# A change to a kernel

A Trainium2 kernel in raw Bass. Each change is traced through the code before it is run; then its result is given, and at the end why.

## The inputs

From the reference program:

~~~python
kernel_name = 'mk_vit_tower_d1_tok_img1024_r4_acc035'
~~~

The reference program's inputs, by name, type and shape:

~~~text
x: float32 [64, 3, 96, 96]
L0_tok_W1: float32 [768, 256]
L0_tok_b1: float32 [256]
L0_tok_W2: float32 [256, 256]
L0_tok_b2: float32 [256]
L0_attn_q_w: float32 [256, 256]
L0_attn_q_b: float32 [256]
L0_attn_k_w: float32 [256, 256]
L0_attn_k_b: float32 [256]
L0_attn_v_w: float32 [256, 256]
L0_attn_v_b: float32 [256]
L0_attn_o_w: float32 [256, 256]
L0_attn_o_b: float32 [256]
L0_ffn_task_ids: int32 [4]
L0_ffn_gw1: float32 [256, 512]
L0_ffn_gb1: float32 [512]
L0_ffn_gw2: float32 [512, 8]
L0_ffn_gb2: float32 [8]
L0_ffn_We1: float32 [8, 256, 512]
L0_ffn_be1: float32 [8, 512]
L0_ffn_We2: float32 [8, 512, 256]
L0_ffn_be2: float32 [8, 256]
L0_ffn_Ws1: float32 [256, 512]
L0_ffn_bs1: float32 [512]
L0_ffn_Ws2: float32 [512, 256]
L0_ffn_bs2: float32 [256]
~~~

## The kernel

This version passes the check below. Parts that the changes do not touch are left out, as marked.

~~~python
import concourse.bass as bass
from concourse import mybir
from contextlib import ExitStack
F32 = mybir.dt.float32
BF16 = mybir.dt.bfloat16
I32 = mybir.dt.int32
U32 = mybir.dt.uint32
ALU = mybir.AluOpType
ACT = mybir.ActivationFunctionType
AX = mybir.AxisListType
ds = bass.ds
P = 128
IMAGES, SEQ = 64, 36
D = 256
CD = D // P
KP = 768 // P
H, DH = 16, 16
HC = H // CD
HID = 512
CH = HID // P
E = 8
T = IMAGES * SEQ
NG = 3 * SEQ
GROUPS = -(-IMAGES // 3)
NL = T - (GROUPS - 1) * NG
ROW = D + 2
REGION = T + P
DUMMY = E * REGION
TILES = 2 * T // P + E - 1
EPS = 1e-5
QUART = 4
C_ID = 0
C_MASK = C_ID + P
C_HEAD = C_MASK + NG
C_TRI = C_HEAD + HC
C_IOTA = C_TRI + P
C_BASE = C_IOTA + E
C_LT = C_BASE + E
C_J = C_LT + E * E
C_TOK = C_J + TILES * E
C_PADT = C_TOK + GROUPS
C_VALID = C_PADT + 1
C_N = C_VALID + 1
CHOOSE = 4
ROUTE = 17
VGAP = P - DH
class Group:
    def __init__(self, turns, turn, r, count):
        self.turns, self.turn, self.r = turns, turn, r
        self.g = turn * turns + r
        self.par = r % 2
        known = isinstance(self.g, int)
        self.exists = not known or 0 <= self.g < count
        self.n = NL if known and self.g == GROUPS - 1 else NG
    def is_number(self, g):
        return isinstance(self.g, int) and self.g == g
    def use(self, slots):
        return self.turn * (self.turns // slots) + self.r // slots + 1
def wait(engine, semaphore, value):
    if isinstance(value, int) and value <= 0:
        return
    engine.wait_ge(semaphore, value)
def wait_alone(engine, semaphore, value):
    if isinstance(value, int) and value <= 0:
        return
    engine.wait_ge(semaphore, value)
    if not isinstance(value, int):
        engine.nop(nofuse=True)
def pipeline(engine, step, depth, count=GROUPS, turns=2):
    start = -(-(depth + 2) // turns) * turns
    stop = (count - 1) // turns * turns
    def run(turn, u):
        step(lambda s: Group(turns, turn + (u - s) // turns, (u - s) % turns, count))
    for t in range(start):
        run(t // turns, t % turns)
    with engine.Fori(start // turns, stop // turns) as turn:
        for u in range(turns):
            run(turn, u)
    for t in range(stop, count + depth):
        run(t // turns, t % turns)
def spread(ap, shape):
    return ap.unsqueeze(1).broadcast_to(shape)
def spread_in(ap, shape):
    return ap.unsqueeze(2).broadcast_to(shape)
def vit_kernel(nc, a):
    ctx = ExitStack()
    with ctx:
        def sb(name, shape, dt=F32):
            return ctx.enter_context(nc.sbuf_tensor(name, shape, dt))
        def sem(name):
            return ctx.enter_context(nc.semaphore(name))
        const = sb("const", [P, C_N])
# ... lines 93 to 109 left out
        gb1c, bs1c = cols[:, 3 * CD:3 * CD + CH], cols[:, 3 * CD + CH:3 * CD + 2 * CH]
        gb2c = cols[0:E, 3 * CD + 2 * CH:]
        rows = sb("rows", [P, 4 * D])
        b2r, vbr, obr, bs2r = (rows[:, i * D:(i + 1) * D] for i in range(4))
        we1 = sb("we1", [P, E * CD * HID])
        resid = sb("resid", [P, GROUPS * D])
        routed = sb("routed", [P, GROUPS * D])
        xn2t_all = sb("xn2t_all", [P, CD, T])
        expo = sb("expo", [P, 1])
        warm = sb("warm", [P, 1])
        arena = sb("arena", [P, E * CH * D + E * HID + E * D])
        we2 = arena[:, 0:E * CH * D]
        be1r = arena[:, E * CH * D:E * CH * D + E * HID]
# ... lines 123 to 136 left out
        def pair(*shape):
            return [piece(*shape), piece(*shape)]
# ... lines 139 to 160 left out
        xn2 = sb("xn2", [P, D])
        gh = [wqk[:, i, 0:CH * NG].rearrange("p (c n) -> p c n", c=CH) for i in range(2)]
        logit_t = [sb(f"logit_t{i}", [E, NG]) for i in range(2)]
        at_ = [E * CH * D]
        def batch(*shape):
            n = GROUPS
            for d in shape:
                n *= d
            v = arena[:, at_[0]:at_[0] + n]
            at_[0] += n
            if len(shape) == 1:
                return v.rearrange("p (g e) -> p g e", g=GROUPS)
            return v.rearrange("p (g k e) -> p g k e", g=GROUPS, k=shape[0])
        logit, order = sb("logit", [P, E]), sb("order", [P, E])
        whose = sb("whose", [P, E], U32)
        top, chosen = batch(E), batch(E)
        before = [batch(E) for i in range(2)]
        place_of, num, den = batch(E), batch(E), batch(E)
        topf, hot, hot_place = batch(2), batch(2, E), batch(2, E)
        gsum = batch(1)
        assert at_[0] <= E * CH * D + E * HID
        slot_f = sb("slot_f", [P, GROUPS * 2])
        gates = sb("gates", [P, GROUPS, 2])
        count_all = sb("count_all", [P, E])
        slot_i = [sb(f"slot_i{i}", [P, 2], U32) for i in range(2)]
        sent = [[sb(f"sent{k}{i}", [P, ROW]) for i in range(2)] for k in range(2)]
        pad = sb("pad", [P, ROW])
        tf = tokw[0:1, 0:8 * E + 5 * TILES * E]
        counts, ntile, start_t, end_t = (tf[:, i * E:(i + 1) * E] for i in range(4))
        wt = tf[:, 4 * E:5 * E]
        tb = [tf[:, 8 * E + i * TILES * E:8 * E + (i + 1) * TILES * E].rearrange("p (j e) -> p j e", e=E)
              for i in range(5)]
# ... lines 193 to 195 left out
        lt_tmp = sb("lt_tmp", [1, E * E])
        left = [0]
        def late(*shape):
            n = shape[0] * (shape[1] if len(shape) > 1 else 1)
            v = routed[:, left[0]:left[0] + n]
            left[0] += n
            assert left[0] <= GROUPS * D
            return v if len(shape) == 1 else v.rearrange("p (c n) -> p c n", c=shape[0])
        xe = [late(ROW) for i in range(4)]
        xe_t = [late(CD, P) for i in range(2)]
        epre = late(HID)
        ehid = [late(HID) for i in range(2)]
        ehid_t = [late(CH, P) for i in range(2)]
        ey = late(D)
        eout = [late(D) for i in range(2)]
        etok = [sb(f"etok{i}", [P, 1], U32) for i in range(4)]
        egate = [sb(f"egate{i}", [P, 1]) for i in range(4)]
        bank = [ctx.enter_context(nc.psum_tensor(f"bank{i}", [P, 512], F32)) for i in range(8)]
        def view(b, c, n):
            return bank[b][:, 0:c * NG].rearrange("p (c n) -> p c n", n=NG)[:, :, 0:n]
        S = {name: sem(name) for name in """
            const_in w1_in w2_in wqk_in wv_in wo_in cols_in rows_in gw1_in gw2_in ws1_in ws2_in we1_in late_in
            patch0_in patch1_in prep_dve prep_steps v_zeroed pool_steps
            emb_done pre_done tanh_done silu_done tok_done ln1_stat ln1_rstd ln1_done base_done t1_done xnt_ready
            qk_done v_done q_ready k_ready km_ready v_ready score_done smax_done diff_done exp_done pt_done
            probt_ready pv_done rsum_done rt_done rt_ready attt_ready o_done x1_done ln2_stat ln2_rstd ln2_done
            t3_done xn2t_ready routed_ready
            gh_done gelu_done logit_done logit_out logitt_done choose route htanh_done rank_done
            scatter0 scatter1 sent_steps sent_ready totals_done table_steps tabled pad_set pads_in padacc_in
            sh_done shgelu_done so_done acc_ready acc_in
            xe0_in xe1_in xe2_in xe3_in xet_done xet_ready meta_done eh_done epre_done egelu_done eht_done eht_ready
            ey_done eyb_done eout_ready ey_steps added out_done
        """.split()}
        block = ctx.enter_context(nc.Block())
        @block.sync
        def _(sp):
            def load(dst, src, s, n=16):
                sp.dma_start(dst, src).then_inc(S[s], 16)
            load(w1, a["w1"], "w1_in")
            def load_patch(G):
                if not G.exists:
                    return
                wait(sp, S["emb_done"], G.g - 1)
                if G.n == NG:
                    src = a["patch"][ds(G.g * P, P), :]
                else:
                    src = a["patch_last"]
                dst = patch[G.par][:, :, 0:G.n]
                sp.dma_start(dst, src.rearrange("p (k n) -> p k n", k=KP)).then_inc(S[f"patch{G.par}_in"], 16)
            load_patch(Group(2, 0, 0, GROUPS))
            load(cols[:], a["cols"], "cols_in")
# ... lines 247 to 253 left out
            def step(at):
                G = at(0)
                if isinstance(G.g, int) and G.g < 2:
                    return
                load_patch(G)
# ... lines 259 to 263 left out
            load(we1[:], a["we1"], "we1_in")
            sp.wait_ge(S["pv_done"], GROUPS)
            sp.wait_ge(S["rt_done"], GROUPS)
            load(we2, a["we2"], "late_in")
            sp.wait_ge(S["pad_set"], 1)
            sp.dma_start(a["slots"][DUMMY:DUMMY + P, :], pad[:]).then_inc(S["pads_in"], 16)
            sp.dma_start(a["acc"][T:T + P, :], pad[:, 0:D]).then_inc(S["acc_in"], 16)
            sp.wait_ge(S["tabled"], 1)
            for e in range(E):
                c = sp.value_load(count_i[0:1, e:e + 1], min_val=0, max_val=T)
                sp.dma_start(a["slots"][ds(c + e * REGION, P), :], pad[:]).then_inc(S["pads_in"], 16)
            sp.wait_ge(S["tabled"], 1)
            sp.wait_ge(S["sent_ready"], 1)
            load(be1r, a["be1"].broadcast_to([P, E * HID]), "late_in")
            load(be2r, a["be2"].broadcast_to([P, E * D]), "late_in")
            sp.wait_ge(S["pads_in"], 16 * (E + 1))
            sp.wait_ge(S["scatter0"], 16 * 2 * (GROUPS // 2))
            sp.wait_ge(S["scatter1"], 16 * 2 * (GROUPS // 2))
            def tile_load(j, u):
                r = sp.value_load(table[0:1, ds(j, 1)], min_val=0, max_val=DUMMY)
                wait(sp, S["xet_done"], j - 3)
                wait(sp, S["meta_done"], j - 3)
                sp.dma_start(xe[u], a["slots"][ds(r, P), :]).then_inc(S[f"xe{u}_in"], 16)
            for j in range(4):
                tile_load(j, j)
# ... lines 289 to 291 left out
            for j in range(TILES // 4 * 4, TILES):
                tile_load(j, j % 4)
            sp.wait_ge(S["added"], 16 * TILES)
        @block.tensor
        def _(pe):
# ... lines 297 to 318 left out
            def norm1_t(G):
                n = G.n
                if G.is_number(0):
                    pe.wait_ge(S["const_in"], 16)
                pe.wait_ge(S["ln1_done"], G.g + 1)
                for c in range(CD):
                    last = nc.tensor.transpose(bank[4][:, c * NG:c * NG + n], xn[0:n, c * P:(c + 1) * P],
                                               ident[0:n, 0:n])
                last.then_inc(S["t1_done"], 1)
            def project_qk(b, first, n):
                for c in range(CD):
                    m = first + c
                    for k in range(CD):
                        last = mm(bank[b][:, c * NG:c * NG + n], wqk[:, k, m * P:(m + 1) * P], xn_t[:, k, 0:n],
                                  start=k == 0, stop=k == CD - 1)
                last.then_inc(S["qk_done"], 1)
            def qkv(new, mid):
                G = new
                n = G.n
                if G.is_number(0):
                    for s in "wqk_in wv_in".split():
                        pe.wait_ge(S[s], 16)
                pe.wait_ge(S["xnt_ready"], G.g + 1)
                wait(pe, S["k_ready"], G.g)
                wait(pe, S["xn2t_ready"], G.g - 1)
                project_qk(6, CD, n)
                if mid.exists:
                    sums_t(mid)
                for k in range(CD):
                    last = mm(bank[5][0:n, 0:D], xn_t[:, k, 0:n], wv[:, k, :], start=k == 0, stop=k == CD - 1)
                last.then_inc(S["v_done"], 1)
                wait(pe, S["probt_ready"], G.g * 4)
                project_qk(0, 0, n)
# ... lines 352 to 362 left out
            def probs_t(G, j):
                n = G.n
                pe.wait_ge(S["exp_done"], G.g * 4 + j + 1)
                for i in range(QUART):
                    last = nc.tensor.transpose(bank[j][0:n, i * NG:i * NG + n], prob[0:n, j * QUART + i, 0:n],
                                               ident[0:n, 0:n])
                last.then_inc(S["pt_done"], 1)
            def values(G, j):
                n = G.n
                pe.wait_ge(S["v_ready"], G.g + 1)
                wait(pe, S["attt_ready"], G.g)
                c = j * QUART // HC
                pe.wait_ge(S["probt_ready"], G.g * 4 + j + 1)
                for h in range(j * QUART, (j + 1) * QUART):
                    at = VGAP + h * P - DH * (h % HC)
                    last = mm(bank[7][:, c * NG:c * NG + n], v_wide[G.par][0:n, at:at + P], prob_t[0:n, h, 0:n],
                              start=h % HC == 0, stop=h % HC == HC - 1)
                if h == H - 1:
                    last.then_inc(S["pv_done"], 1)
# ... lines 382 to 402 left out
            def norm2_t(G):
                n = G.n
                pe.wait_ge(S["ln2_done"], G.g + 1)
                for c in range(CD):
                    last = nc.tensor.transpose(bank[6][:, c * NG:c * NG + n], xn2[0:n, c * P:(c + 1) * P],
                                               ident[0:n, 0:n])
                last.then_inc(S["t3_done"], 1)
            def step_a(at):
# ... lines 411 to 420 left out
                    probs_t(mid, 0)
                    probs_t(mid, 1)
                    probs_t(mid, 2)
                    values(mid, 0)
                    probs_t(mid, 3)
                    values(mid, 1)
                if new.exists:
                    norm1_t(new)
                if old.exists:
                    norm2_t(old)
                if mid.exists:
                    values(mid, 2)
                    values(mid, 3)
                if new.exists:
                    qkv(new, mid)
                elif mid.exists:
                    sums_t(mid)
            pipeline(pe, step_a, 2)
            def route_hidden(G):
                n = G.n
                wait(pe, S["gelu_done"], G.g - 1)
                for m in range(CH):
                    for k in range(CD):
                        last = mm(bank[G.par][:, m * NG:m * NG + n], gw1[:, k, m * P:(m + 1) * P],
                                  xn2t_all[:, k, ds(G.g * NG, n)], start=k == 0, stop=k == CD - 1)
                last.then_inc(S["gh_done"], 1)
            def route_logits(G):
                n = G.n
                pe.wait_ge(S["gelu_done"], G.g + 1)
                wait(pe, S["logit_out"], G.g - 1)
                for c in range(CH):
                    last = mm(bank[2 + G.par][0:E, 0:n], gw2[:, c, :], gh[G.par][:, c, 0:n], start=c == 0,
                              stop=c == CH - 1)
                last.then_inc(S["logit_done"], 1)
            def logits_t(G):
                n = G.n
                wait(pe, S["choose"], (G.g - 2) * CHOOSE + 1)
                wait_alone(pe, S["logit_out"], G.g + 1)
                nc.tensor.transpose(bank[4 + G.par][0:n, 0:E], logit_t[G.par][:, 0:n], ident[0:E, 0:E]).then_inc(
                    S["logitt_done"], 1)
            def step_b(at):
                new, mid, old = at(0), at(1), at(2)
                if new.exists:
                    route_hidden(new)
                if mid.exists:
                    route_logits(mid)
                if old.exists:
                    logits_t(old)
            pe.wait_ge(S["gw1_in"], 16)
            pe.wait_ge(S["gw2_in"], 16)
            pe.wait_ge(S["xn2t_ready"], GROUPS)
            pe.wait_ge(S["probt_ready"], 4 * GROUPS)
            pipeline(pe, step_b, 2)
            def rank():
                pe.wait_ge(S["route"], 11)
                ranks = bank[6][0:NG, 0:GROUPS * E]
                mm(ranks, tri[0:NG, 0:NG], chosen[0:NG].rearrange("p g e -> p (g e)"), start=True, stop=False)
                mm(ranks, ones[0:NG, 0:NG], before[1][0:NG].rearrange("p g e -> p (g e)"), start=False,
                   stop=True).then_inc(S["rank_done"], 1)
                mm(bank[7][0:1, 0:E], ones[0:NG, 0:1], count_all[0:NG, :], start=True, stop=True).then_inc(
                    S["totals_done"], 1)
            def shared_hidden(G):
                n = G.n
                wait(pe, S["shgelu_done"], G.g - 1)
                for m in range(CH):
                    for k in range(CD):
                        last = mm(bank[G.par][:, m * NG:m * NG + n], ws1[:, k, m * P:(m + 1) * P],
                                  xn2t_all[:, k, ds(G.g * NG, n)], start=k == 0, stop=k == CD - 1)
                last.then_inc(S["sh_done"], 1)
            def shared_out(G):
                n = G.n
                if G.is_number(0):
                    pe.wait_ge(S["choose"], CHOOSE * GROUPS)
                pe.wait_ge(S["shgelu_done"], G.g + 1)
                wait(pe, S["acc_ready"], G.g - 1)
# ... lines 496 to 499 left out
            def step_c(at):
                if at(0).exists:
                    shared_hidden(at(0))
                if at(1).exists:
                    shared_out(at(1))
                if at(0).is_number(2):
                    rank()
# ... lines 507 to 515 left out
            def expert_of(G):
                return pe.value_load(table[0:1, ds(G.g + TILES, 1)], min_val=0, max_val=E - 1)
            def rows_t(G):
                u4 = G.r
                wait(pe, S["xet_ready"], G.g - 1)
                pe.wait_ge(S[f"xe{u4}_in"], 16 * G.use(4))
                for c in range(CD):
                    last = nc.tensor.transpose(bank[G.par][:, c * P:(c + 1) * P], xe[u4][:, c * P:(c + 1) * P],
                                               ident[:, :])
                last.then_inc(S["xet_done"], 1)
            def up(G):
                e = expert_of(G)
                pe.wait_ge(S["xet_ready"], G.g + 1)
                wait(pe, S["epre_done"], G.g - 1)
                for k in range(CD):
                    last = mm(bank[2 + G.par][:, :], xe_t[G.par][:, k, :], we1[:, ds(e * (CD * HID) + k * HID, HID)],
                              start=k == 0, stop=k == CD - 1)
                last.then_inc(S["eh_done"], 1)
            def hidden_t(G):
                pe.wait_ge(S["egelu_done"], G.g + 1)
                wait(pe, S["eht_ready"], G.g - 1)
                for c in range(CH):
                    last = nc.tensor.transpose(bank[4 + G.par][:, c * P:(c + 1) * P], ehid[G.par][:, c * P:(c + 1) * P],
                                               ident[:, :])
                last.then_inc(S["eht_done"], 1)
            def down(G):
                e = expert_of(G)
                pe.wait_ge(S["eht_ready"], G.g + 1)
                wait(pe, S["ey_steps"], (G.g - 2) * 2 + 1)
                for c in range(CH):
                    last = mm(bank[6 + G.par][:, 0:D], ehid_t[G.par][:, c, :], we2[:, ds(e * (CH * D) + c * D, D)],
                              start=c == 0, stop=c == CH - 1)
                last.then_inc(S["ey_done"], 1)
            def step_d(at):
                if at(1).exists:
                    up(at(1))
                if at(0).exists:
                    rows_t(at(0))
                if at(3).exists:
                    down(at(3))
                if at(2).exists:
                    hidden_t(at(2))
            pipeline(pe, step_d, 3, TILES, 4)
        @block.scalar
        def _(act):
            def act_tanh(G):
                wait(act, S["silu_done"], G.g)
                act.wait_ge(S["pre_done"], G.g + 1)
                nc.scalar.activation(tanh_h[:, :, 0:G.n], pre[:, :, 0:G.n], ACT.Tanh, scale=0.5).then_inc(
                    S["tanh_done"], 1)
            def act_rt(G):
                act.wait_ge(S["rt_done"], G.g + 1)
                nc.scalar.copy(rsum_t[:, :, 0:G.n], view(4, 2 * CD, G.n)[:, CD:, :]).then_inc(S["rt_ready"], 1)
            def act_exp(G, j):
                n = G.n
                act.wait_ge(S["diff_done"], G.g * 4 + j + 1)
                wait(act, S["pt_done"], (G.g - 1) * 4 + j + 1)
                wait(act, S["rsum_done"], (G.g - 1) * 3 + 1)
                nc.scalar.activation(prob[0:n, j * QUART:(j + 1) * QUART, 0:n], diff[j % 2][0:n, :, 0:n], ACT.Exp,
                                     scale=DH ** -0.5).then_inc(S["exp_done"], 1)
            def act_probt(G, j):
                n = G.n
                act.wait_ge(S["pt_done"], G.g * 4 + j + 1)
                wait(act, S["pv_done"], G.g)
                nc.scalar.copy(prob_t[0:n, j * QUART:(j + 1) * QUART, 0:n], view(j, QUART, n)[0:n]).then_inc(
                    S["probt_ready"], 1)
            def act_xnt(G):
                act.wait_ge(S["t1_done"], G.g + 1)
                nc.scalar.copy(xn_t[:, :, 0:G.n], view(4, CD, G.n)).then_inc(S["xnt_ready"], 1)
            def act_xn2t(G):
                act.wait_ge(S["t3_done"], G.g + 1)
                nc.scalar.copy(xn2t_all[:, :, ds(G.g * NG, G.n)], view(6, CD, G.n)).then_inc(S["xn2t_ready"], 1)
            def act_qk(G, i, dst, b):
                n = G.n
                act.wait_ge(S["qk_done"], G.g * 2 + i + 1)
                for c in range(CD):
                    m = (1 - i) * CD + c
                    last = nc.scalar.activation(dst[:, c, 0:n], bank[b][:, c * NG:c * NG + n], ACT.Identity,
                                                bias=qkbc[:, m:m + 1])
                last.then_inc(S["q_ready" if i else "k_ready"], 1)
            def step_a(at):
# ... lines 597 to 617 left out
                if new.exists:
                    act_qk(new, 1, q_t[new.par], 0)
            act.wait_ge(S["cols_in"], 16)
            nc.scalar.activation(warm[:], cols[:, 0:1], ACT.Tanh)
            pipeline(act, step_a, 2)
            def act_gelu(G):
                n = G.n
                act.wait_ge(S["gh_done"], G.g + 1)
                wait(act, S["logit_done"], G.g - 1)
                for m in range(CH):
                    last = nc.scalar.activation(gh[G.par][:, m, 0:n], bank[G.par][:, m * NG:m * NG + n], ACT.Gelu,
                                                bias=gb1c[:, m:m + 1])
                last.then_inc(S["gelu_done"], 1)
            def step_b(at):
                if at(0).exists:
                    act_gelu(at(0))
            pipeline(act, step_b, 2)
            act.wait_ge(S["route"], 10)
            nc.scalar.activation(num[0:NG], num[0:NG], ACT.Tanh, scale=0.5).then_inc(S["htanh_done"], 1)
            def act_shared(G):
                n = G.n
                act.wait_ge(S["sh_done"], G.g + 1)
                act.wait_ge(S["logit_done"], GROUPS)
                wait(act, S["so_done"], G.g - 1)
                for m in range(CH):
                    last = nc.scalar.activation(gh[G.par][:, m, 0:n], bank[G.par][:, m * NG:m * NG + n],
                                                ACT.Gelu_apprx_tanh, bias=bs1c[:, m:m + 1])
                last.then_inc(S["shgelu_done"], 1)
            def acc_store(G):
                act.wait_ge(S["acc_ready"], G.g + 1)
                act.dma_start(a["acc"][ds(G.g * NG, G.n), :], resid[0:G.n, ds(G.g * D, D)]).then_inc(S["acc_in"], 16)
            def step_c(at):
                if at(0).exists:
                    act_shared(at(0))
                if at(2).exists:
                    acc_store(at(2))
            pipeline(act, step_c, 2)
            def act_rows(G):
                act.wait_ge(S["xet_done"], G.g + 1)
                nc.scalar.copy(xe_t[G.par][:, :, :], bank[G.par][:, 0:D].rearrange("p (c n) -> p c n", c=CD)).then_inc(
                    S["xet_ready"], 1)
            def act_egelu(G):
                act.wait_ge(S["epre_done"], G.g + 1)
                wait(act, S["eht_done"], G.g - 1)
                nc.scalar.activation(ehid[G.par][:, :], epre[:, :], ACT.Gelu_apprx_tanh).then_inc(S["egelu_done"], 1)
            def step_d(at):
                if at(0).exists:
                    act_rows(at(0))
                if at(1).exists:
                    act_egelu(at(1))
            pipeline(act, step_d, 3, TILES, 4)
        @block.vector
        def _(dve):
            V = nc.vector
# ... lines 672 to 677 left out
            def dve_pre(G):
                n = G.n
                dve.wait_ge(S["emb_done"], G.g + 1)
                wait(dve, S["silu_done"], G.g)
                for m in range(CD):
                    last = V.tensor_scalar(pre[:, m, 0:n], bank[4][:, m * NG:m * NG + n], b1c[:, m:m + 1], None,
                                           ALU.add)
                last.then_inc(S["pre_done"], 1)
            def dve_silu(G):
                n = G.n
                dve.wait_ge(S["tanh_done"], G.g + 1)
                wait(dve, S["tok_done"], G.g)
                V.scalar_tensor_tensor(out=silu[:, :, 0:n], in0=tanh_h[:, :, 0:n], scalar=1.0, in1=pre[:, :, 0:n],
                                       op0=ALU.add, op1=ALU.mult).then_inc(S["silu_done"], 1)
            def largest(G, j):
                n = G.n
                dve.wait_ge(S["score_done"], G.g * 4 + j + 1)
                wait(dve, S["diff_done"], (G.g - 1) * 4 + j + 1)
                V.reduce_max(smax[0:n, j * QUART:(j + 1) * QUART], view(j, QUART, n)[0:n], AX.X).then_inc(
                    S["smax_done"], 1)
            def below(G, j):
                n = G.n
                dve.wait_ge(S["smax_done"], G.g * 4 + j + 1)
                wait(dve, S["exp_done"], G.g * 4 + j - 1)
                V.tensor_tensor(diff[j % 2][0:n, :, 0:n], view(j, QUART, n)[0:n],
                                spread_in(smax[0:n, j * QUART:(j + 1) * QUART], [n, QUART, n]),
                                ALU.subtract).then_inc(S["diff_done"], 1)
# ... lines 705 to 713 left out
            def dve_norm1(G):
                n = G.n
                dve.wait_ge(S["ln1_rstd"], G.g * 2 + 2)
                wait(dve, S["t1_done"], G.g)
                V.tensor_scalar(xn[0:n, :], tok[0:n, :], mv[0:n, 0, 0:1], rstd[0:n, 0, :], ALU.subtract,
                                ALU.mult).then_inc(S["ln1_done"], 1)
# ... lines 720 to 729 left out
            def dve_norm2(G):
                n = G.n
                dve.wait_ge(S["ln2_rstd"], G.g * 2 + 2)
                wait(dve, S["t3_done"], G.g)
                wait(dve, S["routed_ready"], G.g)
                V.tensor_scalar(xn2[0:n, :], resid[0:n, ds(G.g * D, D)], mv[0:n, 1, 0:1], rstd[0:n, 1, :],
                                ALU.subtract, ALU.mult).then_inc(S["ln2_done"], 1)
# ... lines 737 to 746 left out
            def dve_attention(G):
                n = G.n
                dve.wait_ge(S["pv_done"], G.g + 1)
                dve.wait_ge(S["rt_ready"], G.g + 1)
                wait(dve, S["o_done"], G.g)
                V.tensor_tensor(att_t[:, :, 0:n], view(7, CD, n), rsum_t[:, :, 0:n], ALU.mult).then_inc(
                    S["attt_ready"], 1)
            def dve_values(G):
                n = G.n
                dve.wait_ge(S["v_done"], G.g + 1)
                dst = v_wide[G.par][0:n, VGAP:].rearrange("p (h d) -> p h d", d=P)[:, :, 0:DH]
                V.tensor_tensor(dst, bank[5][0:n, 0:D].rearrange("p (h d) -> p h d", d=DH),
                                vbr[0:n, :].rearrange("p (h d) -> p h d", d=DH), ALU.add).then_inc(S["v_ready"], 1)
# ... lines 760 to 793 left out
            def dve_logits(G):
                wait(dve, S["logitt_done"], G.g - 1)
                dve.wait_ge(S["logit_done"], G.g + 1)
                V.tensor_scalar(logit_t[G.par][:, 0:G.n], bank[2 + G.par][0:E, 0:G.n], gb2c, None, ALU.add).then_inc(
                    S["logit_out"], 1)
            def choose(G):
                n = G.n
                r = S["choose"]
                dve.wait_ge(S["logitt_done"], G.g + 1)
                V.tensor_copy(logit[0:n, :], bank[4 + G.par][0:n, 0:E]).then_inc(r, 1)
                wait_alone(dve, r, G.g * CHOOSE + 1)
                V.max(order[0:n, :], logit[0:n, :]).then_inc(r, 1)
                wait_alone(dve, r, G.g * CHOOSE + 2)
                V.max_index(whose[0:n, :], order[0:n, :], logit[0:n, :]).then_inc(r, 1)
                V.tensor_copy(of_group(top, E, G), order[0:n, :])
                dve.wait_ge(r, G.g * CHOOSE + 3)
                V.tensor_copy(of_group(topf, 2, G), whose[0:n, 0:2]).then_inc(r, 1)
            def of_group(x, width, G):
                return x[0:G.n].rearrange("p g e -> p (g e)")[:, ds(G.g * width, width)]
            def step_b(at):
                if at(1).exists:
                    dve_logits(at(1))
                if at(2).exists:
                    choose(at(2))
            dve.wait_ge(S["pv_done"], GROUPS)
            V.memset(top[:, GROUPS - 1, :], 0.0)
            V.memset(topf[:, GROUPS - 1, :], 0.0).then_inc(S["prep_dve"], 1)
            dve.wait_ge(S["prep_dve"], 2)
            pipeline(dve, step_b, 2)
            def dve_shared(G):
                n = G.n
                r = resid[0:n, ds(G.g * D, D)]
                dve.wait_ge(S["so_done"], G.g + 1)
                V.tensor_tensor(r, bank[4 + G.par][0:n, 0:D], r, ALU.add).then_inc(S["acc_ready"], 1)
            rt = S["route"]
            nth = [0]
            def after(instruction):
                nth[0] += 1
                instruction.then_inc(rt, 1)
                dve.wait_ge(rt, nth[0])
            dve.wait_ge(S["choose"], CHOOSE * GROUPS)
            a2 = lambda x: x[0:NG]
            four = [NG, GROUPS, 2, E]
# ... lines 837 to 841 left out
            V.memset(before[0][:, 0:1, :], 0.0)
            after(V.tensor_copy(a2(before[0])[:, 1:, :], a2(chosen)[:, 0:GROUPS - 1, :]))
            for i in range(5):
                old, new, by = a2(before[i % 2]), a2(before[(i + 1) % 2]), 1 << i
                V.tensor_copy(new[:, 0:by, :], old[:, 0:by, :])
                after(V.tensor_tensor(new[:, by:, :], old[:, by:, :], old[:, 0:GROUPS - by, :], ALU.add))
            after(V.tensor_tensor(a2(num), a2(top), a2(top)[:, :, 0:1].broadcast_to([NG, GROUPS, E]), ALU.subtract))
            after(V.tensor_tensor(count_all[0:NG, :], a2(before[1])[:, GROUPS - 1, :], a2(chosen)[:, GROUPS - 1, :],
                                  ALU.add))
            dve.wait_ge(S["htanh_done"], 1)
            after(V.tensor_scalar(a2(den), a2(num), -1.0, 1.0, ALU.mult, ALU.add))
            after(V.reciprocal(a2(den), a2(den)))
            after(V.scalar_tensor_tensor(out=a2(num).rearrange("p g e -> p (g e)"),
                                         in0=a2(num).rearrange("p g e -> p (g e)"), scalar=1.0,
                                         in1=a2(den).rearrange("p g e -> p (g e)"), op0=ALU.add, op1=ALU.mult))
            after(V.reduce_sum(a2(gsum).rearrange("p g e -> p (g e)"), a2(num), AX.X))
            after(V.reciprocal(a2(gsum), a2(gsum)))
            after(V.tensor_tensor(gates[0:NG], a2(num)[:, :, 0:2], a2(gsum).broadcast_to([NG, GROUPS, 2]), ALU.mult))
            assert nth[0] == ROUTE, nth[0]
            dve.wait_ge(S["routed_ready"], GROUPS)
            dve.wait_ge(S["pool_steps"], GROUPS)
            for g in range(2):
                dve_shared(Group(2, 0, g, GROUPS))
            dve.wait_ge(S["rank_done"], 1)
# ... lines 866 to 871 left out
            def then(instruction):
                done[0] += 1
                instruction.then_inc(st, 1)
                dve.wait_ge(st, done[0])
            def by_expert(x):
                return spread(x, [1, TILES, E])
# ... lines 878 to 892 left out
            def table_rest():
                jv = const[0:1, C_J:C_J + TILES * E].rearrange("p (j e) -> p j e", e=E)
                then(V.tensor_tensor(tb[0], jv, by_expert(start_t), ALU.is_ge))
                then(V.tensor_tensor(tb[1], jv, by_expert(end_t), ALU.is_lt))
                then(V.tensor_tensor(tb[0], tb[0], tb[1], ALU.mult))
                then(V.scalar_tensor_tensor(out=tb[2], in0=jv, scalar=float(P), in1=by_expert(wt), op0=ALU.mult,
                                            op1=ALU.add))
            def table_sums():
                then(V.tensor_tensor(tb[3], tb[0], tb[2], ALU.mult))
                then(V.tensor_tensor(tb[4], tb[0], by_expert(const[0:1, C_IOTA:C_IOTA + E]), ALU.mult))
                then(V.reduce_sum(table_f[:, 0:TILES], tb[3], AX.X))
                then(V.reduce_sum(table_f[:, TILES:2 * TILES], tb[4], AX.X))
            def table_idle():
                then(V.reduce_sum(table_f[:, 2 * TILES:], tb[0], AX.X))
                then(V.tensor_scalar(table_f[:, 2 * TILES:], table_f[:, 2 * TILES:], -float(DUMMY), float(DUMMY),
                                     ALU.mult, ALU.add))
                then(V.tensor_tensor(table_f[:, 0:TILES], table_f[:, 0:TILES], table_f[:, 2 * TILES:], ALU.add))
                V.tensor_copy(table[:, :], table_f[:, 0:2 * TILES]).then_inc(S["tabled"], 1)
            def build(G):
                n = G.n
                st = S["sent_steps"]
                wait(dve, S[f"scatter{G.par}"], (G.use(2) - 1) * 32)
                for k in range(2):
                    out = sent[k][G.par]
                    V.tensor_copy(out[0:n, 0:D], routed[0:n, ds(G.g * D, D)])
                    V.tensor_copy(out[0:n, D:D + 1], const[0:n, ds(G.g + C_TOK, 1)])
                    V.tensor_copy(out[0:n, D + 1:D + 2],
                                  gates[0:n].rearrange("p g k -> p (g k)")[:, ds(G.g * 2 + k, 1)])
                V.tensor_copy(slot_i[G.par][0:n, :], slot_f[0:n, ds(G.g * 2, 2)]).then_inc(S["sent_ready"], 1)
            def step_c(at):
                if at(1).exists and not (at(1).is_number(0) or at(1).is_number(1)):
                    dve_shared(at(1))
                if at(0).exists:
                    build(at(0))
                for g, table_part in enumerate((table_first, table_rest, table_sums, table_idle)):
                    if at(0).is_number(g + 2):
                        table_part()
            pipeline(dve, step_c, 3)
            def expert_of(G):
                return dve.value_load(table[0:1, ds(G.g + TILES, 1)], min_val=0, max_val=E - 1)
            def dve_epre(G):
                e = expert_of(G)
                dve.wait_ge(S["eh_done"], G.g + 1)
                wait(dve, S["egelu_done"], G.g)
                V.tensor_tensor(epre[:, :], bank[2 + G.par][:, :], be1r[:, ds(e * HID, HID)], ALU.add).then_inc(
                    S["epre_done"], 1)
            def dve_eht(G):
                dve.wait_ge(S["eht_done"], G.g + 1)
                V.tensor_copy(ehid_t[G.par][:, :, :],
                              bank[4 + G.par][:, :].rearrange("p (c n) -> p c n", c=CH)).then_inc(S["eht_ready"], 1)
            def dve_meta(G):
                dve.wait_ge(S[f"xe{G.r}_in"], 16 * G.use(4))
                wait(dve, S["added"], (G.g - 3) * 16)
                V.tensor_copy(etok[G.r][:, :], xe[G.r][:, D:D + 1])
                V.tensor_copy(egate[G.r][:, :], xe[G.r][:, D + 1:D + 2]).then_inc(S["meta_done"], 1)
            def dve_ey(G):
                e = expert_of(G)
                dve.wait_ge(S["ey_done"], G.g + 1)
                dve.wait_ge(S["meta_done"], G.g + 1)
                V.tensor_tensor(ey[:, :], bank[6 + G.par][:, 0:D], be2r[:, ds(e * D, D)], ALU.add).then_inc(
                    S["ey_steps"], 1)
                wait(dve, S["added"], (G.g - 1) * 16)
                dve.wait_ge(S["ey_steps"], G.g * 2 + 1)
                V.tensor_scalar(eout[G.par][:, :], ey[:, :], egate[G.r][:, :], None, ALU.mult).then_inc(
                    S["ey_steps"], 1)
            def step_d(at):
                if at(3).exists:
                    dve_eht(at(3))
                if at(1).exists:
                    dve_epre(at(1))
                    dve_meta(at(1))
                if at(3).exists:
                    dve_ey(at(3))
            dve.wait_ge(S["late_in"], 48)
            pipeline(dve, step_d, 3, TILES, 4)
        @block.gpsimd
        def _(pool):
            G_ = nc.gpsimd
            G_.memset(expo[:], -0.5)
            G_.memset(v_wide[0], 0.0)
            G_.memset(v_wide[1], 0.0).then_inc(S["v_zeroed"], 1)
            G_.memset(pad[:], 0.0).then_inc(S["prep_steps"], 1)
            pool.wait_ge(S["const_in"], 16)
            pool.wait_ge(S["prep_steps"], 1)
            G_.tensor_copy(pad[:, D:D + 1], const[:, C_PADT:C_PADT + 1]).then_inc(S["pad_set"], 1)
            pool.wait_ge(S["rows_in"], 16)
            def pool_rstd(G, i, stat_sem, steps, rstd_sem):
                n = G.n
                wait_alone(pool, S[stat_sem], (G.g + 1) * steps)
                G_.tensor_scalar(rstd[0:n, i, :], mv[0:n, i, 1:2], EPS, None, ALU.add).then_inc(S[rstd_sem], 1)
                pool.wait_ge(S[rstd_sem], G.g * 2 + 1)
                G_.tensor_tensor(rstd[0:n, i, :], rstd[0:n, i, :], expo[0:n, :], ALU.pow).then_inc(S[rstd_sem], 1)
            def pool_base(G):
                n = G.n
                G_.tensor_tensor(resid[0:n, ds(G.g * D, D)], tok[0:n, :], obr[0:n, :], ALU.add).then_inc(
                    S["base_done"], 1)
            def pool_keep(G):
                n = G.n
                r = resid[0:n, ds(G.g * D, D)]
                wait_alone(pool, S["ln2_done"], G.g + 1)
                G_.tensor_copy(routed[0:n, ds(G.g * D, D)], xn2[0:n, :]).then_inc(S["routed_ready"], 1)
                G_.tensor_tensor(r, r, bs2r[0:n, :], ALU.add).then_inc(S["pool_steps"], 1)
            def pool_keys(G):
                n = G.n
                pool.wait_ge(S["k_ready"], G.g + 1)
                for c in range(CD):
                    last = G_.tensor_tensor(km[G.par][:, c * HC:(c + 1) * HC, 0:n],
                                            spread(k_t[:, c, 0:n], [P, HC, n]),
                                            spread_in(const[:, C_HEAD:C_HEAD + HC], [P, HC, n]), ALU.mult)
                    last.then_inc(S["km_ready"], 1)
# ... lines 1003 to 1014 left out
            pipeline(pool, step_a, 2)
            def send(G):
                n = G.n
                wait_alone(pool, S["sent_ready"], G.g + 1)
                for k in range(2):
                    G_.indirect_dma_start(
                        out=a["slots"], out_offset=bass.IndirectOffsetOnAxis(ap=slot_i[G.par][0:n, k:k + 1], axis=0),
                        in_=sent[k][G.par][0:n, :], in_offset=None).then_inc(S[f"scatter{G.par}"], 16)
            def step_c(at):
                if at(0).exists:
                    send(at(0))
            pipeline(pool, step_c, 1)
            def add_rows(G):
                pool.wait_ge(S["ey_steps"], (G.g + 1) * 2)
                wait_alone(pool, S["added"], G.g * 16)
                G_.indirect_dma_start(
                    out=a["acc"], out_offset=bass.IndirectOffsetOnAxis(ap=etok[G.r][:, 0:1], axis=0),
                    in_=eout[G.par][:, :], in_offset=None, compute_op=ALU.add).then_inc(S["added"], 16)
            def step_d(at):
                if at(3).exists:
                    add_rows(at(3))
            pool.wait_ge(S["acc_in"], 16 * (GROUPS + 1))
            pipeline(pool, step_d, 3, TILES, 4)
            pool.wait_ge(S["added"], 16 * TILES)
def constants():
    import numpy as np
# ... lines 1041 to 1057 left out
def kernel(**inputs):
# ... lines 1059 to 1062 left out
    C, G, PS = 3, 6, 16
    def chunks(w):
        return np.ascontiguousarray(w.reshape(-1, P, w.shape[-1]).transpose(1, 0, 2))
# ... lines 1066 to 1092 left out
    a = {k[3:]: nc.dram_tensor(k, v.shape, F32, kind="ExternalInput").ap() for k, v in arrays.items()}
    a["slots"] = nc.dram_tensor("slots", [DUMMY + P, ROW], F32, kind="Internal").ap()
    a["acc"] = nc.dram_tensor("out_acc", [T + P, D], F32, kind="ExternalOutput").ap()
# ... lines 1096 to 1099 left out
~~~

## The check

Each version is built for the chip and then run in the instruction-level simulator with its race detector on. The run must end, and the outputs must be finite and agree with the reference within bounds. A version can fail by a data race, a semaphore race, a deadlock, NaN or inf, wrong values, a read of memory that it has not written, or a refusal by the build. The simulator fills memory that was never written with NaN and refuses most reads of bytes that still belong to an earlier tile.

## Change 1, to the kernel above

~~~diff
--- before.py
+++ after.py
@@ -23,7 +23,7 @@
 NG = 3 * SEQ
 GROUPS = -(-IMAGES // 3)
 NL = T - (GROUPS - 1) * NG
-ROW = D + 2
+ROW = D + 1 + E
 REGION = T + P
 DUMMY = E * REGION
 TILES = 2 * T // P + E - 1
@@ -41,8 +41,9 @@
 C_PADT = C_TOK + GROUPS
 C_VALID = C_PADT + 1
 C_N = C_VALID + 1
-CHOOSE = 4
-ROUTE = 17
+CHOOSE = 5
+ROUTE = 16
+SENDS = 4
 VGAP = P - DH
 class Group:
     def __init__(self, turns, turn, r, count):
@@ -113,7 +114,7 @@
         b2r, vbr, obr, bs2r = (rows[:, i * D:(i + 1) * D] for i in range(4))
         we1 = sb("we1", [P, E * CD * HID])
         resid = sb("resid", [P, GROUPS * D])
-        routed = sb("routed", [P, GROUPS * D])
+        routed = sb("routed", [P, GROUPS * ROW])
         xn2t_all = sb("xn2t_all", [P, CD, T])
         expo = sb("expo", [P, 1])
         warm = sb("warm", [P, 1])
@@ -173,17 +174,16 @@
             return v.rearrange("p (g k e) -> p g k e", g=GROUPS, k=shape[0])
         logit, order = sb("logit", [P, E]), sb("order", [P, E])
         whose = sb("whose", [P, E], U32)
-        top, chosen = batch(E), batch(E)
+        chosen = batch(E)
         before = [batch(E) for i in range(2)]
         place_of, num, den = batch(E), batch(E), batch(E)
         topf, hot, hot_place = batch(2), batch(2, E), batch(2, E)
         gsum = batch(1)
         assert at_[0] <= E * CH * D + E * HID
         slot_f = sb("slot_f", [P, GROUPS * 2])
-        gates = sb("gates", [P, GROUPS, 2])
         count_all = sb("count_all", [P, E])
-        slot_i = [sb(f"slot_i{i}", [P, 2], U32) for i in range(2)]
-        sent = [[sb(f"sent{k}{i}", [P, ROW]) for i in range(2)] for k in range(2)]
+        slot_now = [sb(f"slot_now{i}", [P, 2], U32) for i in range(SENDS)]
+        sent = [sb(f"sent{i}", [P, ROW]) for i in range(SENDS)]
         pad = sb("pad", [P, ROW])
         tf = tokw[0:1, 0:8 * E + 5 * TILES * E]
         counts, ntile, start_t, end_t = (tf[:, i * E:(i + 1) * E] for i in range(4))
@@ -199,7 +199,7 @@
             n = shape[0] * (shape[1] if len(shape) > 1 else 1)
             v = routed[:, left[0]:left[0] + n]
             left[0] += n
-            assert left[0] <= GROUPS * D
+            assert left[0] <= GROUPS * ROW
             return v if len(shape) == 1 else v.rearrange("p (c n) -> p c n", c=shape[0])
         xe = [late(ROW) for i in range(4)]
         xe_t = [late(CD, P) for i in range(2)]
@@ -221,7 +221,7 @@
             probt_ready pv_done rsum_done rt_done rt_ready attt_ready o_done x1_done ln2_stat ln2_rstd ln2_done
             t3_done xn2t_ready routed_ready
             gh_done gelu_done logit_done logit_out logitt_done choose route htanh_done rank_done
-            scatter0 scatter1 sent_steps sent_ready totals_done table_steps tabled pad_set pads_in padacc_in
+            scatter0 scatter1 scatter2 scatter3 sent_steps sent_ready totals_done table_steps tabled pad_set pads_in padacc_in
             sh_done shgelu_done so_done acc_ready acc_in
             xe0_in xe1_in xe2_in xe3_in xet_done xet_ready meta_done eh_done epre_done egelu_done eht_done eht_ready
             ey_done eyb_done eout_ready ey_steps added out_done
@@ -277,8 +277,8 @@
             load(be1r, a["be1"].broadcast_to([P, E * HID]), "late_in")
             load(be2r, a["be2"].broadcast_to([P, E * D]), "late_in")
             sp.wait_ge(S["pads_in"], 16 * (E + 1))
-            sp.wait_ge(S["scatter0"], 16 * 2 * (GROUPS // 2))
-            sp.wait_ge(S["scatter1"], 16 * 2 * (GROUPS // 2))
+            for i in range(SENDS):
+                sp.wait_ge(S[f"scatter{i}"], 16 * 2 * len(range(i, GROUPS, SENDS)))
             def tile_load(j, u):
                 r = sp.value_load(table[0:1, ds(j, 1)], min_val=0, max_val=DUMMY)
                 wait(sp, S["xet_done"], j - 3)
@@ -424,12 +424,12 @@
                     values(mid, 0)
                     probs_t(mid, 3)
                     values(mid, 1)
+                    values(mid, 2)
                 if new.exists:
                     norm1_t(new)
                 if old.exists:
                     norm2_t(old)
                 if mid.exists:
-                    values(mid, 2)
                     values(mid, 3)
                 if new.exists:
                     qkv(new, mid)
@@ -472,7 +472,7 @@
             pe.wait_ge(S["probt_ready"], 4 * GROUPS)
             pipeline(pe, step_b, 2)
             def rank():
-                pe.wait_ge(S["route"], 11)
+                pe.wait_ge(S["route"], 10)
                 ranks = bank[6][0:NG, 0:GROUPS * E]
                 mm(ranks, tri[0:NG, 0:NG], chosen[0:NG].rearrange("p g e -> p (g e)"), start=True, stop=False)
                 mm(ranks, ones[0:NG, 0:NG], before[1][0:NG].rearrange("p g e -> p (g e)"), start=False,
@@ -632,7 +632,7 @@
                 if at(0).exists:
                     act_gelu(at(0))
             pipeline(act, step_b, 2)
-            act.wait_ge(S["route"], 10)
+            act.wait_ge(S["choose"], CHOOSE * GROUPS)
             nc.scalar.activation(num[0:NG], num[0:NG], ACT.Tanh, scale=0.5).then_inc(S["htanh_done"], 1)
             def act_shared(G):
                 n = G.n
@@ -805,8 +805,8 @@
                 V.max(order[0:n, :], logit[0:n, :]).then_inc(r, 1)
                 wait_alone(dve, r, G.g * CHOOSE + 2)
                 V.max_index(whose[0:n, :], order[0:n, :], logit[0:n, :]).then_inc(r, 1)
-                V.tensor_copy(of_group(top, E, G), order[0:n, :])
-                dve.wait_ge(r, G.g * CHOOSE + 3)
+                V.tensor_scalar(of_group(num, E, G), logit[0:n, :], order[0:n, 0:1], None, ALU.subtract).then_inc(r, 1)
+                dve.wait_ge(r, G.g * CHOOSE + 4)
                 V.tensor_copy(of_group(topf, 2, G), whose[0:n, 0:2]).then_inc(r, 1)
             def of_group(x, width, G):
                 return x[0:G.n].rearrange("p g e -> p (g e)")[:, ds(G.g * width, width)]
@@ -816,7 +816,7 @@
                 if at(2).exists:
                     choose(at(2))
             dve.wait_ge(S["pv_done"], GROUPS)
-            V.memset(top[:, GROUPS - 1, :], 0.0)
+            V.memset(num[:, GROUPS - 1, :], 0.0)
             V.memset(topf[:, GROUPS - 1, :], 0.0).then_inc(S["prep_dve"], 1)
             dve.wait_ge(S["prep_dve"], 2)
             pipeline(dve, step_b, 2)
@@ -845,7 +845,6 @@
                 old, new, by = a2(before[i % 2]), a2(before[(i + 1) % 2]), 1 << i
                 V.tensor_copy(new[:, 0:by, :], old[:, 0:by, :])
                 after(V.tensor_tensor(new[:, by:, :], old[:, by:, :], old[:, 0:GROUPS - by, :], ALU.add))
-            after(V.tensor_tensor(a2(num), a2(top), a2(top)[:, :, 0:1].broadcast_to([NG, GROUPS, E]), ALU.subtract))
             after(V.tensor_tensor(count_all[0:NG, :], a2(before[1])[:, GROUPS - 1, :], a2(chosen)[:, GROUPS - 1, :],
                                   ALU.add))
             dve.wait_ge(S["htanh_done"], 1)
@@ -856,7 +855,9 @@
                                          in1=a2(den).rearrange("p g e -> p (g e)"), op0=ALU.add, op1=ALU.mult))
             after(V.reduce_sum(a2(gsum).rearrange("p g e -> p (g e)"), a2(num), AX.X))
             after(V.reciprocal(a2(gsum), a2(gsum)))
-            after(V.tensor_tensor(gates[0:NG], a2(num)[:, :, 0:2], a2(gsum).broadcast_to([NG, GROUPS, 2]), ALU.mult))
+            rows_out = routed[0:NG, :].rearrange("p (g r) -> p g r", g=GROUPS)
+            V.tensor_copy(rows_out[:, :, D:D + 1], const[0:NG, C_TOK:C_TOK + GROUPS].unsqueeze(2))
+            after(V.tensor_tensor(rows_out[:, :, D + 1:], a2(num), a2(gsum).broadcast_to([NG, GROUPS, E]), ALU.mult))
             assert nth[0] == ROUTE, nth[0]
             dve.wait_ge(S["routed_ready"], GROUPS)
             dve.wait_ge(S["pool_steps"], GROUPS)
@@ -910,24 +911,18 @@
                 V.tensor_copy(table[:, :], table_f[:, 0:2 * TILES]).then_inc(S["tabled"], 1)
             def build(G):
                 n = G.n
-                st = S["sent_steps"]
-                wait(dve, S[f"scatter{G.par}"], (G.use(2) - 1) * 32)
-                for k in range(2):
-                    out = sent[k][G.par]
-                    V.tensor_copy(out[0:n, 0:D], routed[0:n, ds(G.g * D, D)])
-                    V.tensor_copy(out[0:n, D:D + 1], const[0:n, ds(G.g + C_TOK, 1)])
-                    V.tensor_copy(out[0:n, D + 1:D + 2],
-                                  gates[0:n].rearrange("p g k -> p (g k)")[:, ds(G.g * 2 + k, 1)])
-                V.tensor_copy(slot_i[G.par][0:n, :], slot_f[0:n, ds(G.g * 2, 2)]).then_inc(S["sent_ready"], 1)
+                wait(dve, S[f"scatter{G.r}"], (G.use(SENDS) - 1) * 32)
+                V.tensor_copy(sent[G.r][0:n, :], routed[0:n, ds(G.g * ROW, ROW)])
+                V.tensor_copy(slot_now[G.r][0:n, :], slot_f[0:n, ds(G.g * 2, 2)]).then_inc(S["sent_ready"], 1)
             def step_c(at):
-                if at(1).exists and not (at(1).is_number(0) or at(1).is_number(1)):
-                    dve_shared(at(1))
+                if at(3).exists and not (at(3).is_number(0) or at(3).is_number(1)):
+                    dve_shared(at(3))
                 if at(0).exists:
                     build(at(0))
                 for g, table_part in enumerate((table_first, table_rest, table_sums, table_idle)):
-                    if at(0).is_number(g + 2):
+                    if at(3).is_number(g + 1):
                         table_part()
-            pipeline(dve, step_c, 3)
+            pipeline(dve, step_c, 6, GROUPS, SENDS)
             def expert_of(G):
                 return dve.value_load(table[0:1, ds(G.g + TILES, 1)], min_val=0, max_val=E - 1)
             def dve_epre(G):
@@ -936,15 +931,14 @@
                 wait(dve, S["egelu_done"], G.g)
                 V.tensor_tensor(epre[:, :], bank[2 + G.par][:, :], be1r[:, ds(e * HID, HID)], ALU.add).then_inc(
                     S["epre_done"], 1)
+                dve.wait_ge(S[f"xe{G.r}_in"], 16 * G.use(4))
+                wait(dve, S["added"], (G.g - 3) * 16)
+                V.tensor_copy(etok[G.r][:, :], xe[G.r][:, D:D + 1])
+                V.tensor_copy(egate[G.r][:, :], xe[G.r][:, ds(e + (D + 1), 1)]).then_inc(S["meta_done"], 1)
             def dve_eht(G):
                 dve.wait_ge(S["eht_done"], G.g + 1)
                 V.tensor_copy(ehid_t[G.par][:, :, :],
                               bank[4 + G.par][:, :].rearrange("p (c n) -> p c n", c=CH)).then_inc(S["eht_ready"], 1)
-            def dve_meta(G):
-                dve.wait_ge(S[f"xe{G.r}_in"], 16 * G.use(4))
-                wait(dve, S["added"], (G.g - 3) * 16)
-                V.tensor_copy(etok[G.r][:, :], xe[G.r][:, D:D + 1])
-                V.tensor_copy(egate[G.r][:, :], xe[G.r][:, D + 1:D + 2]).then_inc(S["meta_done"], 1)
             def dve_ey(G):
                 e = expert_of(G)
                 dve.wait_ge(S["ey_done"], G.g + 1)
@@ -960,7 +954,6 @@
                     dve_eht(at(3))
                 if at(1).exists:
                     dve_epre(at(1))
-                    dve_meta(at(1))
                 if at(3).exists:
                     dve_ey(at(3))
             dve.wait_ge(S["late_in"], 48)
@@ -990,7 +983,7 @@
                 n = G.n
                 r = resid[0:n, ds(G.g * D, D)]
                 wait_alone(pool, S["ln2_done"], G.g + 1)
-                G_.tensor_copy(routed[0:n, ds(G.g * D, D)], xn2[0:n, :]).then_inc(S["routed_ready"], 1)
+                G_.tensor_copy(routed[0:n, ds(G.g * ROW, D)], xn2[0:n, :]).then_inc(S["routed_ready"], 1)
                 G_.tensor_tensor(r, r, bs2r[0:n, :], ALU.add).then_inc(S["pool_steps"], 1)
             def pool_keys(G):
                 n = G.n
@@ -1018,12 +1011,13 @@
                 wait_alone(pool, S["sent_ready"], G.g + 1)
                 for k in range(2):
                     G_.indirect_dma_start(
-                        out=a["slots"], out_offset=bass.IndirectOffsetOnAxis(ap=slot_i[G.par][0:n, k:k + 1], axis=0),
-                        in_=sent[k][G.par][0:n, :], in_offset=None).then_inc(S[f"scatter{G.par}"], 16)
+                        out=a["slots"],
+                        out_offset=bass.IndirectOffsetOnAxis(ap=slot_now[G.r][0:n, k:k + 1], axis=0),
+                        in_=sent[G.r][0:n, :], in_offset=None).then_inc(S[f"scatter{G.r}"], 16)
             def step_c(at):
                 if at(0).exists:
                     send(at(0))
-            pipeline(pool, step_c, 1)
+            pipeline(pool, step_c, 1, GROUPS, SENDS)
             def add_rows(G):
                 pool.wait_ge(S["ey_steps"], (G.g + 1) * 2)
                 wait_alone(pool, S["added"], G.g * 16)
~~~

### Trace

1. The hunks, in order.
 - ROW 258 → 265, CHOOSE 4 → 5, ROUTE 17 → 16, new SENDS = 4.
 - `routed` grows from 22·256 to 22·265 floats. `top` and `gates` go, so the arena batch offsets shift.
 - `slot_now` ×4 and `sent` ×4 replace `slot_i` ×2 and `sent` 2×2. The late limit becomes GROUPS·ROW. Semaphores scatter2 and scatter3 are added.
 - SP waits on four scatter semaphores.
 - PE: `values(mid, 2)` moves above `norm1_t`/`norm2_t`; `rank` waits for route 10.
 - ACT: the tanh on `num` waits on `choose` instead of `route`.
 - DVE: `choose` writes `num`; `num` is memset; the route chain loses a subtract; tokens and gates go into `routed`; `build`, `step_c` and its pipeline change; `dve_meta` folds into `dve_epre`.
 - Pool: `pool_keep` uses the ROW stride; `send` uses four slots.

2. Space and views. `routed` adds 198 floats (792 B), `sent` 112 B, `pad` 28 B, and `gates` gives back 176 B, so growth is small. Late pieces: 4·265 + 512 + 512 + 1024 + 1024 + 256 + 512 = 4900 floats, against 5830. The arena batch shrinks by 176 floats. The semaphore list is below the 256 on the core, of which some are reserved.

3. `choose` by hand, G = 0. The copy brings 1, `max` 2, `max_index` 3, the new `tensor_scalar` 4, `topf` 5. `tensor_scalar` reads `logit` (wait 1) and the pointer scalar `order[0:n, 0:1]` (the wait for 2 comes after `max`). `whose` is read after 4, which needs `max_index` as well. For G = 1, `V.max` runs after 6, so the old `order` reads are done. The new operand is a [n,1] fp32 scalar in SBUF, a form the Trainium skill's VectorE page allows. PE's `(G.g - 2) * CHOOSE + 1` still names the logit copy. At G = 21 the total is 110 = CHOOSE·GROUPS.

4. Is the meaning kept? `num` was sorted logits minus the first; it is now unsorted logits minus the maximum. tanh(x/2), then (1+t)/(1−t), gives exp(x), and the sum over 8 experts does not depend on order. So entry e is the softmax weight of expert e, and the chosen experts' weights equal the former first two sorted entries. Arguments are at most 0, so the denominator is at least 1. Rows 36..107 of group 21 hold zeros from the memset, giving exp 1: finite.

5. Who orders ACT's tanh on `num`? `act.wait_ge(S["choose"], CHOOSE * GROUPS)` is met only when the last `topf` copy completes, after every `num` write. The memset was waited for with `dve.wait_ge(S["prep_dve"], 2)`. DVE next touches `num` after `htanh_done`. In the printed lines no route instruction writes `num` before that. Lines 837 to 841 are left out.

6. Route numbering. ACT's old wait of 10 named the subtract, and 11 named `count_all`. With the subtract gone, `count_all` is 10, which is what `rank` waits for, and the chain stands at 16 where the assert checks it. Both ranking operands come earlier in the chain.

7. Could the moved arena views overwrite phase A data? Before `choose(0)` only two memsets write: `num` group 21 at offsets 872–879 and `topf` at 1098–1099 of the batch area. They follow `pv_done` 22. `choose(0)` needs `logitt_done`, which follows PE's `xn2t_ready` 22 and `probt_ready` 88. Which piece sits under those few floats is in left-out lines; nothing printed shows a late reader there.

8. `routed` rows. `pool_keep` fills columns g·265..+255; the token copy fills 256; the gates fill 257..264. The token copy lies ahead of the gate instruction that `after` waits for, the same shape as the copy pairs in the `before` loop. `routed_ready` 22 is awaited before `build`. For group 21 `build` reads 36 rows, all written. Every one of 265 columns therefore has a writer.

9. The DVE pipeline with depth 6, 22 groups, 4 turns: start = 8, stop = 20, loop turns 2..4, tail t = 20..27. `at(3)` equals 1, 2, 3, 4 at t = 4..7, all in the static prologue, so the four table parts run once, in order. `dve_shared` through `at(3)` covers 2..21 at t = 5..24, with r%2 equal to the group's parity. In the loop, t = 8..19 gives `at(3)` = 5..16, all existing.

10. Scatter slots. `build(4)`: use = 2, so it waits for scatter0 ≥ 32, the two DMAs of group 0. `build(20)` waits for 160. Pool: start 4, stop 20, sends 0..21. Totals are 6, 6, 5, 5 groups, matching `len(range(i, GROUPS, SENDS))`. Each `sent` and `slot_now` therefore has its own semaphore and is drained before reuse; a full count means landed data, as the Trainium skill's DMA page says.

11. Does the later table or shared step close a cycle? `build(4)` needs only Pool, which needs `sent_ready`. `table_first` is left out in its body; `rank` on PE runs at t = 2 after `shared_out(1)`, which DVE's two early `dve_shared` calls serve. PE's `shared_out(4)` waits for `acc_ready` 3, given at DVE t = 5. SP's per-expert pads wait for `tabled` at t = 7; no build waits on SP. No cycle.

12. Late reuse of `routed`. SP loads `xe` only after all scatters have finished, hence after all builds have read. `be1r` overwrites the batch area after `tabled` and `sent_ready`, when the route chain is finished and `rank_done` has been awaited.

13. `egate` reads `xe[G.r][:, ds(e + (D + 1), 1)]`, e in 0..7, so columns 257..264: inside ROW. The waits of `dve_meta` moved with it (`xe{r}_in`, `added`), and the call was already next to `dve_epre`. Pad rows have zero there and PADT in column 256.

14. `values(mid, 2)` now waits for `probt_ready` 4G+3 before `norm1_t`. Could ACT await `t1_done` or `t3_done` before copying quarter 2? `probs_t(mid, 2)` and `probs_t(mid, 3)` are already issued, so ACT's exponentials precede the transposes. The ACT order in `step_a` is left out, so this stays open; a cycle would need `act_xnt` or `act_xn2t` ahead of `act_probt(mid, 2)`. In bank 7 quarter 2 opens c = 1 after c = 0 has stopped, so clearing bits harms nothing.

15. Weighing: every printed count, slot and column closes. The riskiest access is the per-expert gate column, closed by the write of `rows_out[:, :, D + 1:]` for all 8 experts. The remaining doubt is a hang from the moved `values(mid, 2)`, resting on unseen lines. The forecast is a pass.

Verdict before the run: it passes the check (chance of passing: 82 in 100).

### Result

The version passed the check.

## Why change 1 passed

A near version failed with a data race:

~~~text
RaceCondition: Single-core race (core 0)
WRITE(logit) without proper synchronization with prior op READ(logit) which is DVE instruction #540, but this WRITE is only synchronized with DVE instructions through #539.
Prior Instruction I-4365 : DVE TensorScalarPtr out=[dt.float32@arena_set+8896:[[14336, 108], [1, 8]]] in=[dt.float32@logit_set:[[8, 108], [1, 8]], dt.float32@order_set:[[8, 108], [1, 1]]] op0=AluOpType.subtract reverse0=False op1=AluOpType.bypass reverse1=False apply_transpose=False is_tensor_scalar_addr=False is_scalar_tensor_tensor=False is_tensor_tensor_scan=False negate_second_output=False  update:S[choose]++1
[cut]
~~~

From that version to this one:

~~~diff
--- before.py
+++ after.py
@@ -807,5 +807,5 @@
                 V.max_index(whose[0:n, :], order[0:n, :], logit[0:n, :]).then_inc(r, 1)
                 V.tensor_scalar(of_group(num, E, G), logit[0:n, :], order[0:n, 0:1], None, ALU.subtract).then_inc(r, 1)
-                dve.wait_ge(r, G.g * CHOOSE + 3)
+                dve.wait_ge(r, G.g * CHOOSE + 4)
                 V.tensor_copy(of_group(topf, 2, G), whose[0:n, 0:2]).then_inc(r, 1)
             def of_group(x, width, G):
~~~

The weakest place is `choose`, where one `logit` buffer serves every group. The new `V.tensor_scalar(of_group(num, E, G), logit[0:n, :], order[0:n, 0:1], ...)` becomes its last reader. The next group's `V.tensor_copy(logit[0:n, :], bank[4 + G.par][0:n, 0:E])` overwrites it, and its own wait, `logitt_done`, counts no DVE instruction.

Only `dve.wait_ge(r, G.g * CHOOSE + 4)` closes this. Per group the copy, `max`, `max_index` and `tensor_scalar` bring 1 to 4, so the wait passes only after that read has completed, and the next write stands behind it in the program.

The near version waited for `+ 3`, which stops at `max_index`. Its message names exactly this: WRITE(logit) against a READ by DVE instruction #540, a `TensorScalarPtr` with subtract, the write being ordered only through #539 (likely `max_index`). Its output offset 8896 is 8192 + 704, the place of `num`.

In the earlier kernel `+ 3` sufficed, because the copy into `top` read `order`, and `max_index`, third, was the last reader of `logit`. The deciding rule comes from the message: queue order on DVE does not order a write after an earlier read there; a wait or an explicit drain must. Whether `+ 3` would harm a chip is not run.

The trace in hindsight. The forecast was right. Step 3 decides it, but only in part: it counts `tensor_scalar` as 4 and quotes the wait for 4, yet uses it only for `whose`, and for G = 1 checks only "the old `order` reads". The overwrite of `logit`, where the near version failed, is not tested. Step 15 picks the gate column as riskiest instead.

The recounts hold: 4900 of 5830 floats, `num` group 21 at 872 to 879, route 10 and 16, `at(3)` = 1 to 4 at t = 4 to 7, scatter totals 6, 6, 5, 5.

Steps 5, 7 and 14 leaned on left-out lines. The pass settles, in the simulator, step 14's hang doubt and step 7's doubt over the moved arena floats.

To carry over. When an added Vector instruction becomes the last reader of a buffer that the next group overwrites on the same engine, check that a wait or an explicit drain before that overwrite covers the new reader, not just the old last one.
